# A change to a kernel

A Trainium2 kernel in Tile. Each change is traced through the code before it is run; then its result is given, and at the end why.

## The inputs

From the reference program:

~~~python
kernel_name = 'mk_recurrent_d1_jaxref_r2_9a3359'
_drawn_inputs = setup_inputs
def setup_inputs(seed: int=0):
    np.random.seed(seed)
    _w = jnp.asarray
    def _L0_attn_setup():
        import jax, jax.numpy as jnp
        import numpy as np
        D_MODEL = 512
        N_HEADS = 16
        D_K = D_MODEL // N_HEADS
        WINDOW = 256
        NEG_INF = -1e+30
        key = jax.random.key(seed)
        ks = jax.random.split(key, 9)
        d = D_MODEL
        scale = 0.02
        return {'x': jax.random.normal(ks[0], (1, 1024, d), dtype=jnp.float32), 'Wq': jax.random.normal(ks[1], (d, d), dtype=jnp.float32) * scale, 'bq': jax.random.normal(ks[2], (d,), dtype=jnp.float32) * scale, 'Wk': jax.random.normal(ks[3], (d, d), dtype=jnp.float32) * scale, 'bk': jax.random.normal(ks[4], (d,), dtype=jnp.float32) * scale, 'Wv': jax.random.normal(ks[5], (d, d), dtype=jnp.float32) * scale, 'bv': jax.random.normal(ks[6], (d,), dtype=jnp.float32) * scale, 'Wo': jax.random.normal(ks[7], (d, d), dtype=jnp.float32) * scale, 'bo': jax.random.normal(ks[8], (d,), dtype=jnp.float32) * scale}
    _L0_attn_in = _L0_attn_setup()
    def _L0_ffn_setup():
        import jax, jax.numpy as jnp
        import numpy as np
        MAX_VAL = 100.0
        key = jax.random.key(seed)
        k1, k2, k3 = jax.random.split(key, 3)
        B, S, D_IN, D_OUT = (4, 4096, 512, 512)
        x = jax.random.normal(k1, (B, S, D_IN), dtype=jnp.float32)
        weights = jax.random.normal(k2, (D_OUT, D_IN), dtype=jnp.float32)
        scale = jnp.ones((D_OUT,), dtype=jnp.float32)
        bias = jax.random.normal(k3, (D_OUT,), dtype=jnp.float32)
        return {'x': x, 'weights': weights, 'scale': scale, 'bias': bias}
    _L0_ffn_in = _L0_ffn_setup()
    _d = {'L0_attn_x': _L0_attn_in['x'], 'L0_attn_Wq': _L0_attn_in['Wq'], 'L0_attn_bq': _L0_attn_in['bq'], 'L0_attn_Wk': _L0_attn_in['Wk'], 'L0_attn_bk': _L0_attn_in['bk'], 'L0_attn_Wv': _L0_attn_in['Wv'], 'L0_attn_bv': _L0_attn_in['bv'], 'L0_attn_Wo': _L0_attn_in['Wo'], 'L0_attn_bo': _L0_attn_in['bo'], 'L0_ffn_weights': _L0_ffn_in['weights'], 'L0_ffn_scale': _L0_ffn_in['scale'], 'L0_ffn_bias': _L0_ffn_in['bias']}
    _x0 = _d['L0_attn_x']
    _d['L0_attn_x'] = jax.random.normal(jax.random.fold_in(jax.random.key(seed), 1), (8, 1024, 512), dtype=_x0.dtype)
    del _x0
    return _d
def setup_inputs(seed=0):
    import zlib
    import numpy as np
    out = dict(_drawn_inputs(seed))
    spreads = {'L0_ffn_scale': (1.0, 0.2)}
    factors = {'L0_attn_bq': 22.212, 'L0_attn_bk': 64.0, 'L0_ffn_bias': 3.253}
    for name, (base, spread) in spreads.items():
        noise = np.random.default_rng([zlib.crc32(name.encode()), seed]).standard_normal(out[name].shape)
        drawn = base * np.exp(spread * noise) if base else spread * noise
        out[name] = jnp.asarray(drawn.astype(out[name].dtype))
    for name, factor in factors.items():
        out[name] = (out[name] * factor).astype(out[name].dtype)
    return out
~~~

## The kernel

This version passes the check below. Parts that the changes do not touch are left out, as marked.

~~~python
import math
from contextlib import ExitStack
import concourse.bass as bass
import concourse.tile as tile
from concourse import mybir
from concourse.masks import make_identity
from concourse._compat import with_exitstack
F32 = mybir.dt.float32
F32R = mybir.dt.float32r
BF16 = mybir.dt.bfloat16
AF = mybir.ActivationFunctionType
ALU = mybir.AluOpType
AX = mybir.AxisListType
P = 128
B = 8
L = 1024
D = 512
H = 16
DK = D // H
WINDOW = 256
NT = L // P
NC = D // P
NH = P // DK
HALF = 512
# ... lines 25 to 57 left out
LAST = {1: 6, 0: 8}
TOTAL = {1: 0, 0: 7}
@with_exitstack
def tile_gated_window_attention(
    ctx: ExitStack,
    tc: tile.TileContext,
    x: bass.AP,
    wq: bass.AP,
    bq: bass.AP,
    wk: bass.AP,
    bk: bass.AP,
    wv: bass.AP,
    bv: bass.AP,
    wo: bass.AP,
    bo: bass.AP,
    fw: bass.AP,
    fscale: bass.AP,
    fbias: bass.AP,
    out: bass.AP,
):
    nc = tc.nc
    PSUM = bass.MemoryType.PSUM
    def pool(name, bufs, **kw):
        return ctx.enter_context(tc.tile_pool(name=name, bufs=bufs, **kw))
    const = pool("const", 1)
    xpool = pool("xpool", 5)
    xres = pool("xres", 3)
# ... lines 85 to 98 stand in the diff
    ctx.enter_context(tc.manual_schedule())
    def head_rows(h):
        return slice(h * DK, (h + 1) * DK)
    def bank(name, dtype=F32, n=512):
        return ps_t.tile([P, n], dtype, tag="bank", name=name)
    def temp(name):
        return tmp.tile([P, D], F32, tag="tmp", name=name)
# ... lines 106 to 108 left out
    def load_x(b, it):
        where, tag = (vpool, "v") if (b, it // 4) == (0, 1) else (xpool, "x")
        t = where.tile([P, D], F32, tag=tag, name=f"x_{b}_{it}")
        nc.sync.dma_start(t, tokens(x, b, it))
        xt[b, it] = t
    staged = {}
    def fetch_weight(name, src, tiles, queue):
        staged[name] = [t[:, o, :] for t in tiles for o in range(t.shape[1])]
        n = D // len(tiles)
        for i, t in enumerate(tiles):
            queue.dma_start(t, src[i * n : (i + 1) * n, :].rearrange("(o p) d -> p o d", p=P))
    def chunks(where, tag, name):
        t = where.tile([P, NC, D], F32, tag=tag, name=name)
        return [t[:, 0:2, :], t[:, 2:4, :]]
    for it in range(4):
        load_x(0, it)
    fetch_weight("wk", wk, chunks(probs, "p", "wk_st"), nc.scalar)
    bias_r = temp("bias_r")[0 : 3 * NC, 0:P]
    for i, src in enumerate((bq, bk, bv)):
        nc.scalar.dma_start(bias_r[i * NC : (i + 1) * NC, :], src.rearrange("(c p) -> c p", p=P))
    bias_c = const.tile([P, 3 * NC], F32, name="bias_c")
    bq_c, bk_c, bv_c = (bias_c[:, i * NC : (i + 1) * NC] for i in range(3))
    for it in range(4, NT):
        load_x(0, it)
    fetch_weight("wq", wq, chunks(probs, "p", "wq_st"), nc.sync)
    fetch_weight("wv", wv, chunks(total, "total1", "wv_st"), nc.sync)
    fetch_weight("fw", fw, chunks(total, "total0", "fw_st"), nc.sync)
    rows = {}
    for name, src in (("fscale", fscale), ("fbias", fbias), ("bo", bo)):
        t = const.tile([P, D], F32, name=f"{name}_r")
        nc.sync.dma_start(t, src.partition_broadcast(P))
        rows[name] = t
    fetch_weight(
        "wo", wo,
        [heads.tile([P, 1, D], F32, tag="a0", name=f"wo_st_{o}") for o in range(NC)], nc.sync,
    )
    ident = const.tile([P, P], F32, name="ident")
    make_identity(nc, ident)
    identb = const.tile([P, P], BF16, name="identb")
    neg_half = const.tile([P, 4], F32, name="neg_half")
    nc.gpsimd.memset(neg_half, -0.5)
    ones = const.tile([P, DK], F32, name="ones")
    nc.gpsimd.memset(ones, 1.0)
    neg1 = const.tile([P, P], BF16, name="neg1")
    nc.gpsimd.memset(neg1, -1.0)
    after = const.tile([P, P], BF16, name="after")
    place_of = const.tile([P, P], BF16, name="place_of")
    stage = temp("stage")[:, 0:P]
    nc.gpsimd.memset(after, 0.0)
    nc.gpsimd.memset(stage, 0.0)
    for h in range(NH):
        own = after[h * MT : (h + 1) * MT, :].rearrange("r (m w) -> r m w", w=NW)
# ... lines 161 to 164 left out
    def more_constants():
        nc.vector.tensor_copy(identb, ident)
        for h in range(NH):
            own = slice(h * MT, (h + 1) * MT)
            nc.vector.tensor_copy(
                stage[own, :].rearrange("r (m w) -> r m w", w=NW),
                ident[own, own].unsqueeze(2).to_broadcast([MT, MT, NW]),
            )
        nc.vector.tensor_copy(place_of, stage)
    class Work:
        def __init__(
            self, cost, run, split=None, edge=False, late=False, ready=None, turn=False,
            opens=False, closes=False, slow=False,
        ):
            self.cost, self.run, self.split = cost, run, split
            self.edge, self.late, self.turn = edge or turn, late, turn
            self.opens, self.closes, self.slow = opens, closes, closes and slow
            self.ready = ready or (lambda: True)
            self.early = False
    wT = {}
    copies = [0]
    def evacuate(dst, src):
        copies[0] += 1
        if copies[0] % 2:
            nc.vector.tensor_copy(dst, src)
        else:
            nc.scalar.copy(dst, src)
# ... lines 192 to 200 stand in the diff
            else:
                ps = bank(f"{name}T_{c}")
            for o in range(NC):
                nc.tensor.transpose(
                    ps[:, o * P : (o + 1) * P], staged[name][o][:, c * P : (c + 1) * P], ident
                )
            if name == "fw":
                sg = temp(f"sign_{c}")
                nc.vector.tensor_scalar(sg, ps, 0.0, 2.0, ALU.is_ge, ALU.mult)
# ... lines 210 to 220 stand in the diff
        mv, rstd, shift_by = {}, {}, {}
        def stats(i, it):
            if i == 0:
                mv[0] = small.tile([P, 4, 2], F32, tag="mv", name=f"mv_{b}_{half}")
            st = small.tile([P, 6], F32, tag="st", name=f"st_{b}_{it}")
            nc.vector.bn_stats(st, xt[b, it])
            nc.vector.bn_aggr(mv[0][:, i, :], st)
        def scale(lo=0, hi=4):
            if lo == 0:
                rstd[0] = small.tile([P, 4], F32, tag="rstd", name=f"rstd_{b}_{half}")
            r = rstd[0][:, lo:hi]
            nc.gpsimd.tensor_scalar(r, mv[0][:, lo:hi, 1], EPS, None, ALU.add)
# ... lines 233 to 235 left out
            shift_by[0] = small.tile([P, 4], F32, tag="nmr", name=f"nmr_{b}_{half}")
            scaled.add((b, half))
            nc.gpsimd.tensor_tensor(shift_by[0], mv[0][:, :, 0], rstd[0], ALU.mult)
            nc.gpsimd.tensor_scalar(shift_by[0], shift_by[0], -1.0, None, ALU.mult)
        def normalise(i, it):
            x = xt[b, it]
            normed.add((b, it))
# ... lines 243 to 250 left out
        def turn(i, it):
            if (b, half) not in xnT:
                xnT[b, half] = seq.tile([P, NC, HALF], F32, tag="xnT", name=f"xnT_{b}_{half}")
            turned.add((b, it))
            ps = bank(f"xnT_ps_{b}_{it}")
            x = xt.pop((b, it))
            normed.discard((b, it))
            for c in range(NC):
                nc.tensor.transpose(ps[:, c * P : (c + 1) * P], x[:, c * P : (c + 1) * P], ident)
            nc.scalar.copy(
                xnT[b, half][:, :, i * P : (i + 1) * P], ps.rearrange("p (c t) -> p c t", c=NC)
            )
# ... lines 263 to 268 left out
    def xn_cols(b, it):
        return xnT[b, it // 4][:, :, (it % 4) * P : (it % 4 + 1) * P]
    vt, qt, kt, gd = {}, {}, {}, {}
    def product(name, pairs, cost, after, ready=None, slow=False):
        hold = []
        n = len(pairs)
        def chunk(i, lo=0, hi=512):
            if i == 0 and lo == 0:
                hold.append(bank(name))
            lhsT, rhs = pairs[i]()
            for q in range(NH):
                cols = head_rows(q)
                nc.tensor.matmul(
                    hold[0][cols, lo:hi], lhsT=lhsT[:, cols], rhs=rhs[:, lo:hi],
                    start=(i == 0 and lo == 0), stop=(i == n - 1), skip_group_check=True,
                )
            if i == n - 1 and hi == 512:
                after(hold[0])
        def work(i):
            def piece(lo, hi, split=None):
                return Work(
                    (hi - lo) / 512 * cost, lambda: chunk(i, lo, hi), split, ready=ready,
                    opens=i == 0 and lo == 0, closes=i == n - 1 and hi == 512, slow=slow,
                )
            def split(part):
                at = min(max(64 * math.ceil(part / cost * 8 - 0.3), 192), 320)
# ... lines 295 to 311 stand in the diff
            if (b, g) not in into:
                into[b, g] = qk.tile([P, L], F32, tag=which, name=f"{which}_{b}_{g}")
            nc.scalar.activation(
                into[b, g][:, half * HALF : (half + 1) * HALF], ps, AF.Identity,
                bias=bias[:, g : g + 1], scale=1.0,
            )
        return product(
            f"{which}_ps_{b}_{g}_{half}",
            [
                (lambda c=c: (wT[w][:, c, g * P : (g + 1) * P], xnT[b, half][:, c, :]))
                for c in range(NC)
            ],
            0.86,
# ... lines 325 to 336 stand in the diff
            y[0] = temp(f"y_{b}_{it}")
            nc.vector.tensor_tensor(ps, ps, rows["fscale"], ALU.mult)
            nc.vector.tensor_tensor(y[0], ps, rows["fbias"], ALU.add)
            nc.gpsimd.tensor_scalar(y[0], y[0], MAX_VAL, -MAX_VAL, ALU.min, ALU.max)
        def squash():
            t[0] = temp(f"t_{b}_{it}")
            nc.scalar.activation(t[0], y[0], AF.Tanh, scale=0.5)
        def finish():
            nc.vector.scalar_tensor_tensor(t[0], t[0], 1.0, y[0], ALU.add, ALU.mult)
            if b not in gd:
                gd[b] = spill.tile([NT, P, D], F32, tag="g", name=f"g_{b}")
            nc.sync.dma_start(gd[b][it], t[0])
        squash = Work(0, squash, ready=lambda: 0 in y)
        finish = Work(0, finish, ready=lambda: 0 in t)
        hold = []
        def passes(i):
            if i == 0:
                hold.append(bank(f"y_ps_{b}_{it}"))
            for c in range(NC):
                nc.tensor.matmul(
                    hold[0], lhsT=part[i][:, c, :], rhs=wT["fw"][:, c, :],
# ... lines 358 to 363 stand in the diff
            passes(1)
        if plain:
            main = product(
                f"y_ps_{b}_{it}",
                [(lambda c=c: (xn_cols(b, it)[:, c, :], wT["fw"].bitcast(F32)[:, c, :]))
                 for c in range(NC)],
                0.86,
                after,
                slow=True,
            )
            return None, main, squash, finish
        halves = [
            Work(1.0, lambda: passes(0), edge=True, ready=lambda: bool(part), opens=True),
            Work(1.0, lambda: passes(1), ready=lambda: bool(hold), closes=True, slow=True),
        ]
        main = Work(
# ... lines 380 to 386 stand in the diff
    pm = const.tile([P, 2, NT, NH], F32, name="pm")
    nc.gpsimd.memset(pm, LOWEST)
    shift = {}
    def quad(name):
        return ps_q.tile([P, NH, 512], F32, tag="quad", name=name)
    def maxima_quad(b, g, n):
        sc = quad(f"s_{b}_{g}_{n}")
        at, fresh = 0, False
        for i, lo, hi in S_QUADS[n]:
            w = hi - lo
            if lo <= i * P < hi:
                for h in range(NH):
                    nc.tensor.matmul(
                        sc[:, h, at + w - P : at + w],
                        lhsT=place_of[head_rows(h), :],
                        rhs=after[head_rows(h), :],
                        start=not fresh,
                        stop=False,
                        skip_group_check=True,
# ... lines 406 to 408 left out
        at = 0
        for i, lo, hi in S_QUADS[n]:
            w = hi - lo
            for h in range(NH):
                nc.tensor.matmul(
# ... lines 414 to 418 left out
                    skip_group_check=True,
# ... lines 420 to 422 left out
        at = 0
# ... lines 424 to 429 left out
    def shift_parts(half):
        its = slice(half * 4, half * 4 + 4)
        m = small.tile([P, 4, NH, 4], F32, tag="m", name="m", bufs=2)
        part = mt.rearrange("p i (h r) -> p i h r", h=NH)[:, its]
        both = pm.rearrange("p c i h -> p i h c")[:, its]
        def reduce(out, of, op=ALU.add, **kw):
# ... lines 436 to 444 left out
    def shift_rows(b, g, half):
        ps = bank(f"mT_ps_{b}_{g}_{half}", BF16)
# ... lines 447 to 452 left out
        at, segs = 0, []
# ... lines 454 to 458 left out
    def probs_quad(b, g, n):
        segs, width = segments(n)
        sc = quad(f"t_{b}_{g}_{n}")
        for k, (f, j, lo, w, at) in enumerate(segs):
            for h in range(NH):
                r = slice(h * DK, h * DK + 3)
                nc.tensor.matmul(
# ... lines 466 to 470 left out
                    skip_group_check=True,
                )
        for f, j, lo, w, at in segs:
            if j * P >= f * HALF:
                for h in range(NH):
                    nc.tensor.matmul(
# ... lines 477 to 481 left out
                        skip_group_check=True,
                    )
        for f, j, lo, w, at in segs:
            q0 = f * HALF + lo
            for h in range(NH):
                nc.tensor.matmul(
# ... lines 488 to 492 left out
                    skip_group_check=True,
# ... lines 494 to 502 left out
    aT = {}
    def attend_quad(b, g, n):
        segs, _ = segments(n)
        for k, (f, j, lo, w, at) in enumerate(segs):
# ... lines 507 to 509 left out
            for h in range(NH):
                nc.tensor.matmul(
# ... lines 512 to 516 left out
                    skip_group_check=True,
                )
    def add_probs(b, g, n):
        def add(f, m, lo, w, at):
            t, p = pts[b, g, TOTAL[f]], pts[b, g, m]
            n_at_once = max(HALF // w, 1)
            for h in range(0, NH, n_at_once):
                hs = slice(h, h + n_at_once)
                nc.gpsimd.tensor_tensor(
                    t[:, hs, lo : lo + w], t[:, hs, lo : lo + w], p[:, hs, at : at + w], ALU.add
                )
        for f, j, lo, w, at in segments(n)[0]:
            if n > TOTAL[f]:
                add(f, n, lo, w, at)
        for f in (0, 1):
            if n == TOTAL[f]:
                for early in range(FIRST[f], n):
                    for f2, j, lo, w, at in segments(early)[0]:
                        if f2 == f:
                            add(f, early, lo, w, at)
    def keep_sum(b, g, f, ps):
        aT[b, g, f] = heads.tile([P, HALF], F32, tag=f"a{f}", name=f"aT_{b}_{g}_{f}")
        nc.scalar.copy(aT[b, g, f], ps)
    def sum_keys(b, g, f):
        ps = bank(f"sum_{b}_{g}_{f}")
        for h in range(NH):
            nc.tensor.matmul(
                ps[head_rows(h), :],
                lhsT=ones,
                rhs=pts[b, g, TOTAL[f]][:, h, :],
                start=True,
                stop=True,
                skip_group_check=True,
            )
        keep_sum(b, g, f, ps)
    sums = {}
    def sum_quad(b, g, n):
        segs, _ = segments(n)
        for k, (f, j, lo, w, at) in enumerate(segs):
            first = n == FIRST[f]
            last = n == LAST[f] and all(s[0] != f for s in segs[k + 1 :])
            if first:
                sums[f] = bank(f"sum_{b}_{g}_{f}")
            for h in range(NH):
                nc.tensor.matmul(
                    sums[f][head_rows(h), lo : lo + w],
# ... lines 563 to 566 left out
                    skip_group_check=True,
# ... lines 568 to 573 left out
    def normalise_heads(b, g, f, part=None):
        cols = slice(0, HALF) if part is None else slice(part * P, (part + 1) * P)
        nc.vector.tensor_tensor(
            aT[b, g, f][:, cols], av[b, g, f][:, cols], aT[b, g, f][:, cols], ALU.mult
        )
    back = {}
    def output_work(b, it):
        def fetch():
            g = xres.tile([P, D], F32, tag="io", name=f"gb_{b}_{it}")
            nc.sync.dma_start(g, gd[b][it])
            xr = xres.tile([P, D], F32, tag="io", name=f"xb_{b}_{it}")
            nc.sync.dma_start(xr, tokens(x, b, it))
            back[it] = g, xr
        def after(ps):
            gb, xr = back.pop(it)
            s = temp(f"s_{b}_{it}")
            nc.vector.tensor_tensor(ps, ps, rows["bo"], ALU.add)
            nc.vector.tensor_tensor(s, ps, gb, ALU.mult)
            nc.gpsimd.tensor_tensor(s, s, xr, ALU.add)
            nc.sync.dma_start(tokens(out, b, it), s)
        pairs = [
# ... lines 595 to 601 stand in the diff
        def ahead():
            nc.gpsimd.tensor_tensor(s, gb, rows["bo"], ALU.mult)
            nc.gpsimd.tensor_tensor(xr, xr, s, ALU.add)
        def rest():
            for part, queue in enumerate((nc.sync, nc.scalar)):
                at = slice(part * 256, part * 256 + 256)
                ps = bank(f"o_ps_{b}_{it}_{part}")
                for g in range(NC):
                    for h in range(NH):
                        cols = slice((it % 4) * P + h * DK, (it % 4) * P + (h + 1) * DK)
                        nc.tensor.matmul(
                            ps[head_rows(h), 0:256],
                            lhsT=aT[b, g, it // 4][:, cols],
                            rhs=wT["wo"][:, g, at],
                            start=(g == 0),
                            stop=(g == NC - 1),
                            skip_group_check=True,
                        )
                nc.vector.tensor_tensor(s[:, at], ps[:, 0:256], gb[:, at], ALU.mult)
                nc.vector.tensor_tensor(s[:, at], s[:, at], xr[:, at], ALU.add)
                queue.dma_start(tokens(out, b, it)[:, :, at], s[:, at])
        return ahead, rest
    def row_work():
        wide = []
        def spread():
            wide.append(temp("bvb").rearrange("p (c t) -> p c t", c=NC))
# ... lines 628 to 651 stand in the diff
    )
    class Block:
        def __init__(self, at, main):
            self.at, self.main, self.head, self.tail = at, main, [], []
            self.early = False
        def work(self):
            def free(fns):
                return [fn if isinstance(fn, Work) else Work(0, fn) for fn in fns]
            works = free(self.head) + self.main + free(self.tail)
            for w in works:
# ... lines 662 to 667 stand in the diff
        for word in text.split():
            kind, number = word[0], word.strip("'")[1:]
            bb = b + word.count("'")
            i = len(blocks)
            if kind == "|":
                for block in blocks:
                    block.early = block.early or block.at == (b, g)
                continue
            if kind == "N":
                half = int(number)
                stats, scale, normalise, turn = norm_work(b + 1, half)
                for k in range(4):
                    done = lambda key=(b + 1, 4 * half + k): key in normed
                    there = lambda key=(b + 1, 4 * half + k): key in xt
                    link(
                        i - 5 + (2 + k // 2 if half else 0) + k // 2,
                        Work(0, stats[k], late=True, ready=there),
                    )
                    by = lambda key=(b + 1, half): key in scaled
                    link(i + half + max(1, k), Work(0, normalise[k], ready=by))
                    link(i + half + 2 + k, Work(0.5, turn[k], turn=True, ready=done))
                link(i - 2 + 2 * half, Work(0, scale, late=True, ready=there))
                continue
            if kind == "-":
                main = []
# ... lines 693 to 704 stand in the diff
            else:
# ... lines 706 to 712 stand in the diff
    for b in range(B):
        for g in range(NC):
            n0 = len(blocks)
            plan(b, g, (OPENING if b == 0 else STEADY if b + 1 < B else CLOSING)[g])
            if b + 1 == B:
                continue
            if g == 0:
                for it in range(4):
                    link(n0 + 1 + it, lambda b=b, it=it: load_x(b + 1, it))
            elif g == 1:
                for k in range(4):
                    ready = lambda key=(b + 1, k - 1): key[1] < 0 or key in turned
                    fn = lambda b=b, it=4 + k: load_x(b + 1, it)
                    link(n0 + 5 + k, Work(0, fn, ready=ready), True)
    for i, fn, tail in links:
        block = blocks[min(max(i, 0), len(blocks) - 1)]
        if isinstance(fn, Work) and fn.cost:
            block.main.insert(len(block.main) - 1, fn)
        elif tail or i >= len(blocks):
            block.tail.append(fn)
        else:
            block.head.append(fn)
    def beside(b, g):
        return [work for block in blocks if block.at == (b, g) for work in block.work()]
    class Beside:
        def __init__(self, work, own):
            self.work = list(work)
            self.own = list(own)
# ... lines 741 to 743 left out
        def closes_slowly(self, want):
            for w in self.work:
                want -= w.cost
                if w.slow or want < 0:
                    return w.slow and want > -0.1
            return False
        def fill(self, want, kept=None, early=False, turns=1):
            spent, edge, put_off = 0.0, [], []
            since, slow, next_open = 9.0, False, False
            while self.work:
                w = self.work[0]
                if early and not w.early:
                    break
                free = w.cost == 0
                if not (free or w.turn or w.ready()):
                    while edge:
                        edge.pop(0).run()
                if not w.ready() or w.turn and turns < 1:
                    if not (free or w.turn):
                        break
                    turns = 0 if w.turn else turns
                    put_off.append(self.work.pop(0))
                    continue
                if w.late:
# ... lines 768 to 773 stand in the diff
                    else:
                        w.run()
                elif spent > want - (0.3 if w.cost == 1 else 0.1):
                    break
                elif w.split:
                    self.work[0:1] = w.split(want - spent)
                    for part in self.work[:2]:
                        part.early = w.early
                    continue
                elif w.edge:
                    edge.append(w)
                else:
# ... lines 786 to 791 stand in the diff
                turns -= w.turn
                spent += w.cost
                self.work.pop(0)
            again = []
            for w in edge:
                if w.turn and next_open and (slow or since < 0.8):
                    again.append(w)
                else:
                    w.run()
            self.work[0:0] = again + put_off
            if again:
                spent -= sum(w.cost for w in again)
# ... lines 804 to 809 stand in the diff
            old = (b, g) != (0, 0)
            own = [0.35, 0, 0.86 * old, 0, 0, 0, 0, 0.35, 0.86]
            sides[b, g] = Beside(beside(b, g), own)
        return sides[b, g]
    norms = [norm_work(0, half) for half in range(2)]
    warm = bank("warm")
    for _ in range(24):
        nc.tensor.transpose(warm[:, 0:P], ident, ident)
    for fn in turn_weight("wk"):
        fn()
    ps = bank("bias_ps")
    nc.tensor.transpose(ps[:, 0 : 3 * NC], bias_r, ident[0 : 3 * NC, 0 : 3 * NC])
    nc.scalar.copy(bias_c, ps[:, 0 : 3 * NC])
    stats, scale, normalise, turn = norms[0]
# ... lines 824 to 829 left out
    for k in range(4):
        turn[k]()
# ... lines 832 to 839 left out
    for fn in turn_weight("wq"):
        fn()
    for w in heads_work(0, 0, 0, "q"):
        w.run()
    for k in range(4):
        norms[1][2][k]()
        norms[1][3][k]()
    for w in heads_work(0, 0, 1, "q"):
        w.run()
# ... lines 849 to 862 stand in the diff
        if n == 6:
            shift_parts(1)
        if n == NQ - 1:
            shift_parts(0)
        start.fill(start.share())
        if n == 7:
            shift_rows(0, 0, 1)
    start.fill(1e9)
    steps = [(b, g, n) for b in range(B) for g in range(NC) for n in range(NQ)]
    for s, (b, g, n) in enumerate(steps):
        last = (b, g) == (B - 1, NC - 1)
        nxt = None if last else (b, g + 1) if g + 1 < NC else (b + 1, 0)
        old = None if (b, g) == (0, 0) else (b, g - 1) if g else (b - 1, NC - 1)
        turn = {0: (b, g, 0), 7: (*nxt, 1) if nxt else None}.get(n)
        add = {LAST[1] + 2: None if last else (b, g, 1), 2: (*old, 0) if old else None}.get(n)
        now, kept = side(b, g), []
        mine = now.own[0]
        share = now.share()
        line = [now, side(*nxt)] if nxt else [now]
        def fill(want, kept=None, turns=1):
            spent = 0.0
# ... lines 884 to 890 stand in the diff
        if s:
            attend_quad(*steps[s - 1])
            if last and n:
                sum_quad(*steps[s - 1])
            else:
                add_probs(*steps[s - 1])
        if add:
            sum_keys(*add)
            invert(*add, 0)
# ... lines 900 to 902 left out
        first = nxt is not None and turn and now.closes_slowly(1.2 - mine)
        if first:
            shift_rows(*turn)
# ... lines 906 to 910 left out
        if turn and not first:
# ... lines 912 to 918 left out
        if add:
            invert(*add, 1)
# ... lines 921 to 927 left out
                normalise_heads(*old, 0)
        if last and n == LAST[1] + 1:
            for part in range(4):
                invert(b, g, 1, part)
            normalise_heads(b, g, 1)
        for w in kept:
# ... lines 934 to 943 stand in the diff
                    w.early = True
                side(*nxt).work[0:0] = now.work
            continue
        for w in behind[:2]:
            w.run()
        del behind[:2]
    b, g = B - 1, NC - 1
# ... lines 951 to 955 left out
    for i, it in enumerate(order):
# ... lines 957 to 961 left out
        if it == order[-1]:
            rest()
            continue
# ... lines 965 to 984 left out
def kernel(**inputs):
# ... lines 986 to 992 left out
    for name in _INS:
        a = _np.ascontiguousarray(inputs[name])
        arrays[f"in_{name}_dram"] = a
        args.append(
            nc.dram_tensor(
# ... lines 998 to 1000 left out
    for i, (shape, dtype) in enumerate(_OUTS):
        dt = _mybir.dt.from_np(_np.dtype(dtype))
        args.append(nc.dram_tensor(f"out_{i}_dram", shape, dt, kind="ExternalOutput").ap())
# ... lines 1004 to 1008 left out
~~~

## The check

Each version is built for the chip and then run in the instruction-level simulator with its race detector on. The run must end, and the outputs must be finite and agree with the reference within bounds. A version can fail by a data race, a semaphore race, a deadlock, NaN or inf, wrong values, a read of memory that it has not written, or a refusal by the build. The simulator fills memory that was never written with NaN and refuses most reads of bytes that still belong to an earlier tile. Tile gives a tile its slot at its first write; tiles of one tag take their slots in the order in which the code first writes them, while other ready work may be reordered; a deadlock over slots is found when the kernel is built.

## Change 1, to the kernel above

~~~diff
--- before.py
+++ after.py
@@ -85,14 +85,18 @@
     seq = pool("seq", 2)
     vpool = pool("vpool", 12)
     qk = pool("qk", 3)
-    heads = pool("heads", 6)
+    heads = pool("heads", 5)
     probs = pool("probs", 2)
     total = pool("total", 1)
     tmp = pool("tmp", 5)
     parts = pool("parts", 1)
+    part_sums = pool("part_sums", 1)
+    sums_p = pool("sums", 1)
+    wvo = pool("wvo", 1)
     rows_p = pool("rows", 1)
     small = pool("small", 4)
     spill = pool("spill", 2, space=bass.MemoryType.DRAM)
+    kept_w = pool("kept_w", 1, space=bass.MemoryType.DRAM)
     ps_q = pool("ps_q", 1, space=PSUM)
     ps_a = pool("ps_a", 2, space=PSUM)
     ps_t = pool("ps_t", 2, space=PSUM)
@@ -192,9 +196,11 @@
     def turn_weight(name):
         def turn(c):
             if c == 0:
-                wT[name] = const.tile(
-                    [P, NC, D], F32R if name == "fw" else F32, name=f"{name}T"
-                )
+                if name == "wo":
+                    shared_tile(name)
+                else:
+                    dtype = F32R if name == "fw" else F32
+                    wT[name] = const.tile([P, NC, D], dtype, name=f"{name}T")
             dst = wT[name]
             if name == "wk" and c % 2:
                 ps = ps_a.tile([P, 512], F32, tag="av", name=f"wkT_{c}")
@@ -210,11 +216,55 @@
                 nc.vector.tensor_scalar(dst[:, c, :], sg, -1.0, None, ALU.add)
             elif name == "wo":
                 nc.scalar.mul(dst[:, c, :], ps, 0.5)
+                wb["turned"] = c
             elif name == "wk":
                 nc.scalar.copy(dst[:, c, :], ps)
             else:
                 evacuate(dst[:, c, :], ps)
         return [lambda c=c: turn(c) for c in range(NC)]
+    BLOCKS = ("A11", "A12", "A22", "S1", "S2", "S3", "S4")
+    wb, weight_d = {}, {}
+    def shared_tile(name):
+        wb["name"] = None
+        t = wvo.tile([P, len(BLOCKS) * D], F32, tag="w", name=f"{name}_shared")
+        if name == "wv":
+            wb["tile"] = t
+            for i, block in enumerate(BLOCKS):
+                wb[block] = t[:, i * D : (i + 1) * D].rearrange("p (c e) -> p c e", c=2)
+        else:
+            wb["tile"] = t[:, 0 : NC * D]
+            wT["wo"] = wb["tile"].rearrange("p (c e) -> p c e", c=NC)
+    def turn_blocks():
+        def turn(c):
+            if c == 0:
+                shared_tile("wv")
+                t = heads.tile([P, D], F32, tag="a1", name="a21")
+                wb["A21"] = t.rearrange("p (c e) -> p c e", c=NC // 2)
+            ps = bank(f"wvT_{c}")
+            for o in range(NC):
+                nc.tensor.transpose(
+                    ps[:, o * P : (o + 1) * P], staged["wv"][o][:, c * P : (c + 1) * P], ident
+                )
+            low, high = (("A11", "A21"), ("A12", "A22"))[c // 2]
+            nc.scalar.copy(wb[low][:, c % 2, :], ps[:, 0:256])
+            nc.vector.tensor_copy(wb[high][:, c % 2, :], ps[:, 256:512])
+        return [lambda c=c: turn(c) for c in range(NC)]
+    def sum_blocks():
+        for out, a, b, op in (
+            ("S1", "A21", "A22", ALU.add),
+            ("S3", "A11", "A21", ALU.subtract),
+            ("S2", "S1", "A11", ALU.subtract),
+            ("S4", "A12", "S2", ALU.subtract),
+        ):
+            nc.vector.tensor_tensor(wb[out], wb[a], wb[b], op)
+    def keep_weight(name):
+        weight_d[name] = kept_w.tile(list(wb["tile"].shape), F32, tag=name, name=f"{name}_d")
+        nc.sync.dma_start(weight_d[name], wb["tile"])
+        wb["name"] = name
+    def load_weight(name):
+        shared_tile(name)
+        nc.sync.dma_start(wb["tile"], weight_d[name])
+        wb["name"] = name
     xnT, scaled, normed, turned = {}, set(), set(), set()
     def norm_work(b, half):
         its = range(4 * half, 4 * half + 4)
@@ -295,17 +345,87 @@
                 return [piece(0, at), piece(at, 512)]
             return piece(0, 512, split)
         return [work(i) for i in range(n)]
-    def values_work(b, it):
-        def after(ps):
-            vt[b, it] = vpool.tile([P, D], F32, tag="v", name=f"v_{b}_{it}")
-            nc.scalar.copy(vt[b, it], ps)
-        return product(
-            f"v_ps_{b}_{it}",
-            [(lambda c=c: (xn_cols(b, it)[:, c, :], wT["wv"][:, c, :])) for c in range(NC)],
-            0.86,
-            after,
-            lambda: (b, it) in turned,
-        )
+    def plus(out, a, b):
+        nc.vector.tensor_tensor(out, a, b, ALU.add)
+    def plus_halves(out, ps):
+        nc.vector.tensor_reduce(out, ps.rearrange("p (n e) -> p e n", n=2), AX.X, ALU.add)
+    class Pair:
+        def __init__(self, name, x, there, close):
+            self.name, self.x, self.there = name, x, there
+            self.prepared = False
+            self.t, hold = {}, []
+            phases = (
+                (("X11", "A11"), ("T2", "S2")),
+                (("T3", "S3"), ("T1", "S1")),
+                (("T4", "A22"), ("X22", "S4")),
+                (("X21", "A12"),),
+            )
+            def matmul(k, part, c):
+                if part == 0 and c == 0:
+                    hold.append(bank(f"{name}_ps_{k}"))
+                lhs, rhs = phases[k][part]
+                for q in range(NH):
+                    cols = head_rows(q)
+                    nc.tensor.matmul(
+                        hold[k][cols, part * 256 : part * 256 + 256],
+                        lhsT=self.t[lhs][:, c, cols], rhs=wb[rhs][:, c, :],
+                        start=(part == 0 and c == 0), stop=(c == 1), skip_group_check=True,
+                    )
+                if part + 1 == len(phases[k]) and c == 1:
+                    close(k, hold[k])
+            ready = lambda: self.prepared and wb["name"] == "wv"
+            atoms = [
+                Work(
+                    0.43, lambda k=k, part=part, c=c: matmul(k, part, c), ready=ready,
+                    opens=part == 0 and c == 0, closes=part + 1 == len(parts_k) and c == 1,
+                    slow=True,
+                )
+                for k, parts_k in enumerate(phases)
+                for part in range(len(parts_k))
+                for c in range(2)
+            ]
+            self.halves = [atoms[:8], atoms[8:]]
+        def prepare(self):
+            t = self.t
+            t.update(self.x())
+            for i in range(1, 5):
+                t[f"T{i}"] = sums_p.tile([P, 2, P], F32, tag=f"t{i}", name=f"{self.name}_t{i}")
+            for out, a, b in (
+                ("T1", "X12", "X11"), ("T2", "X22", "T1"), ("T3", "X22", "X12"), ("T4", "X21", "T2"),
+            ):
+                nc.gpsimd.tensor_tensor(t[out], t[a], t[b], ALU.subtract)
+            self.prepared = True
+        def then_prepare(self, other):
+            self.halves[1].insert(2, Work(0, other.prepare, ready=other.there))
+    LO, HI = slice(0, 256), slice(256, 512)
+    def part_sum(name, i):
+        return part_sums.tile([P, 256], F32, tag=f"u{i}", name=f"{name}_u{i}")
+    def values_pair(b, i, j):
+        name = f"v_{b}_{i}"
+        u = {}
+        def x():
+            return {
+                f"X{d + 1}{n + 1}": xn_cols(b, it)[:, 2 * d : 2 * d + 2, :]
+                for d in range(2) for n, it in enumerate((i, j))
+            }
+        def close(k, ps):
+            if k == 0:
+                u[0], u[1] = part_sum(name, 0), part_sum(name, 1)
+                plus_halves(u[1], ps)
+                nc.scalar.copy(u[0], ps[:, LO])
+            elif k == 1:
+                for it in (i, j):
+                    vt[b, it] = vpool.tile([P, D], F32, tag="v", name=f"v_{b}_{it}")
+                u[2], u[3] = part_sum(name, 2), part_sum(name, 3)
+                plus(u[2], ps[:, LO], u[1])
+                plus(vt[b, j][:, HI], ps[:, HI], u[2])
+                plus(u[3], ps[:, HI], u[1])
+            elif k == 2:
+                plus(vt[b, i][:, HI], ps[:, LO], u[2])
+                plus(vt[b, j][:, LO], ps[:, HI], u[3])
+            else:
+                plus(vt[b, i][:, LO], ps[:, LO], u[0])
+        return Pair(name, x, lambda: (b, i) in turned and (b, j) in turned, close)
     def heads_work(b, g, half, which):
         w, bias, into = {"q": ("wq", bq_c, qt), "k": ("wk", bk_c, kt)}[which]
         def after(ps):
@@ -325,12 +445,14 @@
             after,
             lambda: all((b, half * 4 + i) in turned for i in range(4)),
         )
+    busy, gate_order = set(), []
     def gate_work(b, it, plain=False):
         part, y, t = {}, {}, {}
         def split():
+            busy.add(gate_order.pop(0))
             src = xn_cols(b, it)
             for i in range(2):
-                part[i] = parts.tile([P, NC, P], F32R, tag=f"x{i}", name=f"x{i}_{b}_{it}", bufs=2)
+                part[i] = parts.tile([P, NC, P], F32R, tag=f"x{i}", name=f"x{i}_{b}_{it}")
             nc.scalar.copy(part[0], src)
             nc.gpsimd.tensor_tensor(part[1], src, part[0].bitcast(F32), ALU.subtract)
         def after(ps):
@@ -358,6 +480,7 @@
                     start=(i == 0 and c == 0), stop=(i == 1 and c == NC - 1),
                 )
             if i:
+                busy.clear()
                 after(hold[0])
         def both():
             passes(0)
@@ -380,7 +503,10 @@
             2.0, both, lambda _: halves, edge=True, ready=lambda: bool(part),
             opens=True, closes=True, slow=True,
         )
-        split = Work(0, split, ready=lambda: (b, it) in turned)
+        gate_order.append((b, it))
+        split = Work(
+            0, split, ready=lambda: (b, it) in turned and not busy and gate_order[0] == (b, it)
+        )
         return split, [main], squash, finish
     mt = const.tile([P, NT, P], BF16, name="mt")
     nc.gpsimd.memset(mt, 0.0)
@@ -595,7 +721,8 @@
             (lambda g=g: (aT[b, g, it // 4][:, (it % 4) * P : (it % 4 + 1) * P], wT["wo"][:, g, :]))
             for g in range(NC)
         ]
-        return fetch, product(f"o_ps_{b}_{it}", pairs, 0.86, after, lambda: it in back, True)
+        ready = lambda: it in back and wb["name"] == "wo"
+        return fetch, product(f"o_ps_{b}_{it}", pairs, 0.86, after, ready, True)
     def last_output(b, it):
         gb, xr = back.pop(it)
         s = temp(f"s_{b}_{it}")
@@ -628,24 +755,27 @@
             nc.vector.tensor_copy(wide[0], bv_c.unsqueeze(2).to_broadcast([P, NC, P]))
         def after(ps):
             nc.vector.scalar_tensor_tensor(rows["bo"], rows["bo"], 0.5, ps, ALU.mult, ALU.add)
-        return spread, product(
-            "bo_ps", [(lambda c=c: (wide[0][:, c, :], wT["wo"][:, c, :])) for c in range(NC)], 0.86, after,
-            lambda: bool(wide), True,
+        there = lambda: wb["turned"] == NC - 1
+        pairs = [(lambda c=c: (wide[0][:, c, :], wT["wo"][:, c, :])) for c in range(NC)]
+        return (
+            [Work(0, spread, ready=there)]
+            + product("bo_ps", pairs, 0.86, after, lambda: bool(wide), True)
+            + [Work(0, lambda: keep_weight("wo"), ready=there)]
         )
     STEADY = (
-        "V4 G2 V5 q20 | V7 G3 V6 k20 q21 G4 k21",
-        "O4 G5 O5 | q30 N0 k30 O6 q31 G6 k31 G7",
-        "N1 O7 O0 | O1 k00' V0' q00' O2 O3 q01'",
-        "k01' V1' | q11' G0' V2' k10' G1' V3' k11' q10'",
+        "V45 G2 | q20 V67 Lo G3 k20 q21 G4 k21",
+        "O4 O5 G5 O6 O7 | q30 N0 k30 q31 G6 k31 N1 G7",
+        "O0 O1 O2 O3 Lv | k00' q00' k01' q01'",
+        "V01' G0' | q11' V23' k10' G1' k11' q10'",
     )
     OPENING = (
-        "V2 G0 V3 V4 G1 V5 V7 V6 G2 k20 q21 k21",
-        "G3 q20 q30 N0 k30 | G4 q31 G5 k31 G6 V0'",
-        "G7 N1 V1' | k00' q00' W0 V2' W1 V3' W2 q01' W3",
-        "k01' G0' R | q11' k10' G1' k11' q10'",
+        "V23 G0 V45 | V67 G1 k20 G2 q21 k21",
+        "G3 W0 q20 W1 G4 | q30 W2 N0 k30 W3 R G5 q31 Lv N1 G6 k31",
+        "G7 V01' | k00' q00' k01' q01'",
+        "G0' V23' | q11' k10' G1' k11' q10'",
     )
     CLOSING = (
-        "V4 V5 | q20 V7 V6 k20 q21 k21",
+        "V45 V67 Lo | q20 k20 q21 k21",
         "O4 O5 | q30 k30 O6 q31 O7 k31",
         "H2 O0 H3 O1 H4 O2 H5 O3 H6 H7 |",
         "-",
@@ -662,6 +792,7 @@
                 w.early = self.early
             return works
     blocks, links = [], []
+    pairs = [values_pair(0, 0, 1)]
     def link(i, fn, tail=False):
         links.append((i, fn, tail))
     def plan(b, g, text):
@@ -693,12 +824,23 @@
             elif kind in "qk":
                 main = heads_work(bb, int(number[0]), int(number[1]), kind)
             elif kind == "V":
-                main = values_work(bb, int(number))
+                pair = values_pair(bb, *(int(n) for n in number))
+                pairs[-1].then_prepare(pair)
+                pairs.append(pair)
+                blocks.append(Block((b, g), pair.halves[0]))
+                main = pair.halves[1]
+            elif kind == "L":
+                blocks[-1].main.append(
+                    Work(
+                        0, lambda name=f"w{number}": load_weight(name),
+                        ready=lambda name=f"w{number}": name in weight_d,
+                    )
+                )
+                continue
             elif kind == "W":
                 main = [Work(0.5, turn_weight("wo")[int(number)], edge=True)]
             elif kind == "R":
-                spread, main = row_work()
-                link(i - 3, spread)
+                main = row_work()
             elif kind == "O":
                 fetch, main = output_work(b - 1, int(number))
                 link(i - 1, fetch)
@@ -706,7 +848,7 @@
                 split, main, squash, finish = gate_work(bb, int(number), kind == "H")
                 if split is not None:
                     link(i - 3, split)
-                later = 1 if b in (0, B - 1) else 0
+                later = 1 if b == 0 else 0
                 link(i + 2 + later, squash)
                 link(i + 3 + later, finish)
             blocks.append(Block((b, g), main))
@@ -768,6 +910,8 @@
                     behind.append(w)
                 elif free and kept is not None:
                     kept.append(w)
+                elif w.opens and shut["banks"] == 2:
+                    break
                 elif free or spent + w.cost <= want + 0.1:
                     if w.edge:
                         edge.append(w)
@@ -786,6 +930,9 @@
                     w.run()
                 if w.opens:
                     next_open = since < 9
+                    shut["banks"] = 2 * (shut["banks"] > 0)
+                if w.closes and w.slow and shut["beside"] and shut["banks"] == 0:
+                    shut["banks"] = 1
                 since += w.cost
                 if w.closes:
                     since, slow, next_open = 0.0, w.slow, False
@@ -804,6 +951,7 @@
                 spent += self.fill(want - spent, kept, early, 0)
             return spent
     behind = []
+    shut = {"beside": False, "banks": 0}
     sides = {}
     def side(b, g):
         if (b, g) not in sides:
@@ -849,14 +997,14 @@
     def woven(works, turns):
         turns = [Work(0.5, fn) for fn in turns]
         return works[:2] + turns[:1] + works[2:] + turns[1:]
-    wv_turns, fw_turns = turn_weight("wv"), turn_weight("fw")
+    wv_turns, fw_turns = turn_blocks(), turn_weight("fw")
     start = heads_work(0, 0, 1, "k")
     start += woven(heads_work(0, 1, 1, "q"), wv_turns[:2])
     start += woven(heads_work(0, 1, 0, "k"), wv_turns[2:])
-    start += values_work(0, 0)
+    start += [Work(0, sum_blocks), Work(0, lambda: keep_weight("wv")), Work(0, pairs[0].prepare)]
     start += woven(heads_work(0, 1, 1, "k"), fw_turns[:2])
     start += woven(heads_work(0, 1, 0, "q"), fw_turns[2:])
-    start += values_work(0, 1)
+    start += pairs[0].halves[0] + pairs[0].halves[1]
     start = Beside(start, [0] * NQ)
     for n in range(NQ):
         maxima_quad(0, 0, n)
@@ -884,7 +1032,7 @@
             for one in line:
                 if spent < want - 0.1:
                     spent += one.fill(want - spent, kept, one is not now, turns)
-                if one.work:
+                if any(w.cost for w in one.work):
                     break
             return spent
         probs_quad(b, g, n)
@@ -934,10 +1082,12 @@
             w.run()
         spent = now.fill(1e9) if n == NQ - 1 else 0.0
         if nxt:
+            shut.update(beside=True, banks=0)
             want = max(share, 2.45 if len(S_QUADS[n]) > 1 else 2.35) - spent
             want -= fill(want)
             if want > 0.5:
                 want -= fill(want, turns=2)
+            shut.update(beside=False, banks=0)
         if n == NQ - 1:
             if nxt:
                 for w in now.work:
~~~

### Trace

1. Diff in order.
- Pools: `heads` 6 to 5 slots per tag; new `part_sums`, `sums`, `wvo` (SBUF) and `kept_w` (DRAM).
- `turn_weight`: "wo" goes to a shared tile and counts `wb["turned"]`.
- `shared_tile`, `turn_blocks`, `sum_blocks`, `keep_weight`, `load_weight`: wv blocks and wo alternate in one slot, tag "w", with DRAM copies.
- `Pair`, `values_pair`: V is computed for two token tiles by seven half-size products; tags t1..t4 and u0..u3.
- `gate_work`: x0/x1 lose `bufs=2`; `busy` and `gate_order` guard them.
- `output_work` and `row_work`: new ready conditions.
- STEADY, OPENING, CLOSING: reordered, with `L` words.
- `plan`: V, L and R branches; `later` only for b == 0.
- `fill`: `shut` limits openings; `line` stops only on costed work.

2. Space. Removed per partition: two [P,4,512] fp32 constants (16 KiB), one slot each of a0 and a1 (4 KiB), one each of x0 and x1 (4 KiB): 24 KiB. Added: 7*512*4 = 14336 B, four u tiles of 1 KiB and four t tiles of 1 KiB: 22 KiB. The total shrinks. No new PSUM tag appears.

3. Is the algebra right? `turn_blocks` puts input half c//2 and output half low/high into A11/A21 and A12/A22, so A is indexed (output, input) and X (input, token). With S1=A21+A22, S2=S1-A11, S3=A11-A21, S4=A12-S2 and T1=X12-X11, T2=X22-T1, T3=X22-X12, T4=X21-T2:
- Phase 0 gives P1 and P6; u1 = P1+P6 and u0 = P1.
- Phase 1 gives P7 and P5; u2 = u1+P7, token j high half = u2+P5, u3 = u1+P5.
- Phase 2: token i high = u2+A22*T4, token j low = u3+S4*X22.
- Phase 3: token i low = u0+A12*X21.
These are Winograd's four outputs, with the sign of T4 matched by addition. Every half of both v tiles is written.

4. PSUM flags. In each phase `start=(part == 0 and c == 0)` clears the bank's bits per quadrant. Part 1's first matmul finds clear bits in columns 256..511 and overwrites, as the Trainium skill's PSUM page states. `plus` has one PSUM and one SBUF operand. `plus_halves` reads both halves as one tensor input, so the one-PSUM-input rule holds. The gpsimd subtractions use SBUF only.

5. Are T tiles overwritten too soon? The atoms number 4+4+4+2 = 14; `halves[1]` starts at T4, and `insert(2, ...)` puts the next prepare after both T4 matmuls. T1, T2 and T3 were read in `halves[0]`. One slot per tag is therefore freed by work already emitted.

6. Shared weight slot. `load_weight` sets `wb["name"] = None` first and the name at its end; Pair atoms require "wv" and outputs require "wo". Lo follows V67, Lv follows O3, and V01' follows Lv. In OPENING, W0 follows V67, and R's spread waits on `wb["turned"] == NC - 1`; the deferred edge W3 is flushed when the next product is not ready. `keep_weight("wo")` precedes Lv, whose ready tests `weight_d`. Reads have writers.

7. x0/x1 with one slot. A split runs only when `not busy and gate_order[0] == (b, it)`, and `busy.clear()` comes after passes(1). The second split is thus emitted after the last reader.

8. `heads`, five slots per tag. Opening: a0 holds four wo_st tiles and the fifth is aT[0,0,0] at (0,1,2). The sixth, at (0,2,2), needs W0..W3 emitted; they stand in g=1. That holds. a1 takes only a21 extra, read last in `sum_blocks`.

9. Steady tag a1. `add` at n = LAST[1]+2 = 8 makes aT[b,g,1]. At (b+1,1,8) the sixth tile needs O4..O7 of batch b emitted. They now lead line g=1, costing 4*3.44+2 = 15.8, before eight steps pass at 2.35 or more. That holds.

10. Steady tag a0. `add` at n = 2 makes aT[old,0]. Writes: aT[b,0,0] at (b,1,2), aT[b,1,0] at (b,2,2), aT[b,2,0] at (b,3,2), aT[b,3,0] at (b+1,0,2), aT[b+1,0,0] at (b+1,1,2). Those are five. The sixth, aT[b+1,1,0], comes at (b+1,2,2). Its slot must come from aT[b,0..3,0], each read by `aT[b, g, it // 4]` in O0, O1, O2 and O3. So O3's first matmuls must already be emitted. STEADY puts "O0 O1 O2 O3 Lv" on line g=2, 10.3 of cost before O3 opens, and only the fills of two steps of that line precede step 2. Six slots covered this instant before; five do not, unless the early mark pulls the outputs into g=1.

11. Can early work cover it? `line = [now, side(*nxt)]` reaches the next line only when no costed work of `now` remains. Line g=1 itself costs 13.8 (O) + 6 (G) + 13.8 (q, k) + about 4 (turns) = 37.5 over about nine or ten steps, since LAST ends at 8. The floor `2.45` gives about 22 there, so slack to run ahead looks absent. `share()` is in left-out lines; its name and use suggest an even spread.

12. The closing batch is harsher. Line g=2 is "H2 O0 H3 O1 H4 O2 H5 O3 H6 H7 |", unchanged. The sixth a0 tile at (7,2,2) needs O3 opened, after four H and three O, 7*3.44 = 24 of cost. Line g=1 there is 27.5, so it likely cannot also give 24 ahead. Two steps of g=2 give under 10.

13. What follows? `keep_sum` is a ScalarE copy into a slot released only by matmuls emitted later. ScalarE is strict FIFO, so the exponentials and tanh behind it wait; the PE's attention matmuls ahead of O3 need those probabilities, and PE matmuls start in program order. `manual_schedule` appears to keep the written order, so the cycle closes, and the allocator should find it while building.

14. `shut`: a break on `w.opens` leaves work in place and `shut` is reset after the fills, before the next `now.fill(1e9)`. No work is lost. `any(w.cost ...)` only lets the next line's early work begin beside free leftovers, guarded by ready.

15. Weighing: algebra, PSUM flags, T slots, weight swap and gate slots close. The a0 tag with five slots does not: the sixth write at step 2 of g=2 precedes O3 in steady and, more strongly, closing lines. The hidden `share()` is the only relief. The forecast is a slot deadlock, found at build.

Verdict before the run: it deadlocks (chance of passing: 33 in 100).

### Result

The version deadlocked.

~~~text
DeadlockException: Deadlock detected!
Tile xb_0_3_5121 (needed by I-5122, InstDMACopy from kernel.py::711) is waiting for a slot of tag 'io' of pool 'xres' (bufs=3); all of that tag's slots are held by gb_0_2_5055, gb_0_3_5119, xb_0_2_5057.
Tile aT_1_1_0_5166 (needed by I-5167, InstTensorCopy from kernel.py::665) is waiting for a slot of tag 'a0' of pool 'heads' (bufs=5); all of that tag's slots are held by aT_0_0_0_1727, aT_0_1_0_2472, aT_0_2_0_3155, aT_0_3_0_3799, aT_1_0_0_4474.
Tile o_ps_0_3_5197 (needed by I-5198, InstMatmult from kernel.py::331) is waiting for a slot of tag 'bank' of pool 'ps_t' (bufs=2); all of that tag's slots are held by o_ps_0_2_5123, sum_1_1_0_5161.
If the tiles on a line above must be live at the same time, raise bufs= for their tag or give some of them another tag.
  line 1154, in kernel: with _tile.TileContext(nc) as tc:
~~~

## Trying a fix

Step 10 found this fault: with `bufs=5`, `aT_1_1_0` is the sixth tile, and `aT_0_0_0` to `aT_0_3_0` still await O3. `o_ps_0_3` lacks a bank that `sum_1_1_0` holds. Tag a0 needs its sixth slot back; a1 can keep five.

~~~diff
--- before.py
+++ after.py
@@ -145,5 +145,6 @@
     fetch_weight(
         "wo", wo,
-        [heads.tile([P, 1, D], F32, tag="a0", name=f"wo_st_{o}") for o in range(NC)], nc.sync,
+        [heads.tile([P, 1, D], F32, tag="a0", name=f"wo_st_{o}", bufs=6) for o in range(NC)],
+        nc.sync,
     )
     ident = const.tile([P, P], F32, name="ident")
@@ -662,5 +663,7 @@
                             add(f, early, lo, w, at)
     def keep_sum(b, g, f, ps):
-        aT[b, g, f] = heads.tile([P, HALF], F32, tag=f"a{f}", name=f"aT_{b}_{g}_{f}")
+        aT[b, g, f] = heads.tile(
+            [P, HALF], F32, tag=f"a{f}", name=f"aT_{b}_{g}_{f}", bufs=6 - f
+        )
         nc.scalar.copy(aT[b, g, f], ps)
     def sum_keys(b, g, f):
~~~

Six a0 slots move the first write that needs O3 from step 2 of g=2 to step 2 of g=3, after the whole g=2 line. The added 2 KiB per partition brings the total to that of the passing kernel: 22 + 2 added against 24 removed. The remaining risks are a1 with five slots in the closing batch, where O7 must open before step 8 of g=1, and a fault in the weight swap that the deadlock hid. Chance of passing: 72 in 100.

The patched version passed the check.

The pass confirms that six `a0` slots remove the deadlock and that five `a1` slots suffice, the closing batch included; the patched version was not run on a chip. For the check the patch cures the fault. It gives up one part of the change, the smaller `a0`. `bufs=6` for `wo_st` and `bufs=6 - f` in `keep_sum` were not tested apart.

## Why change 1 failed

Rule, from the message and the code: a write that needs a slot can never run when, for every holder, a last reader itself waits for that write or for work held behind it. Standing before those readers in code order is not enough for a deadlock: `xb_0_3` (I-5122) is written before the products of O2 and O3, whose `after` reads all three `io` holders, and the patched version passes with the three `io` slots unchanged. `keep_sum` writes one `a0` tile at n = 2 of each following group, and O3 of the next batch is the last reader of a batch's four. The earlier kernel's six slots left one free for this write.

On a chip. The build stops while the instructions are being ordered, so no program exists and nothing reaches a chip.

The trace in hindsight. The forecast was right. Step 10 decided it: it names the sixth write, (b+1,2,2), the five holders and O3. Step 13 closed the loop by a guess: "exponentials and tanh behind it wait". The message shows a loop through the `bank` slots instead; the ScalarE route is not shown. Step 11 leaned on the hidden `share()`; the result settles that O3 did not run ahead for b = 0. The closing-batch case of step 12 was not run with five `a0` slots; the patched version gives it six. The figures 24 and 22 KiB, 27.5 and 7*3.44 = 24.08 recount. Step 11's 37.5 does not: by `link(i + half + 2 + k, Work(0.5, turn[k], turn=True, ready=done))` only three of the eight turns, 1.5 of cost, land on line g=1, which so costs 35.0. The other five land on line g=2, two of them in O0 and O2, so step 10's 10.3 before O3 is about 11.3. Neither slip changes the forecast.

To carry over. When a pool's `bufs` is cut while the work order also moves, list, for each tag of that pool, the tiles live at each new write, and check that the last reader of one of them is already emitted there, or can run without that write and the work held behind it; tags of one pool can differ, as `a0` and `a1` did.
